# Scheduling of the residual-base additions on the Pool engine in a fused attention plus spline feed-forward kernel

A Trainium2 kernel in raw Bass, reviewed for correctness before it was run.

## The reference

~~~python
import numpy as np
import jax
import jax.numpy as jnp
def _softmax(x, axis=-1):
    return jax.nn.softmax(x, axis=axis)
def _gelu(x):
    return jax.nn.gelu(x, approximate=True)
def _silu(x):
    return jax.nn.silu(x)
def _sigmoid(x):
    return jax.nn.sigmoid(x)
def _layernorm(x, axis=-1, eps=1e-05):
    m = jnp.mean(x, axis=axis, keepdims=True)
    v = jnp.var(x, axis=axis, keepdims=True)
    return (x - m) / jnp.sqrt(v + eps)
def _scatter_add(tgt, idx, src, axis=0):
    return tgt.at[idx].add(src)
def _segment_sum(src, seg, n):
    return jax.ops.segment_sum(src, seg, n)
kernel_name = 'mk_prb_d1_jaxref_r8_bbc253'
def setup_inputs(seed: int=0):
    np.random.seed(seed)
    _w = jnp.asarray
    def _L0_attn_setup():
        import math
        import jax, jax.numpy as jnp
        import numpy as np
        B, T, C = (2, 256, 256)
        H, G = (16, 4)
        D = C // H
        KV = G * D
        SOFT_CAP = 50.0
        EPS = 1e-06
        def _rmsnorm(x, w):
            rms = jnp.linalg.norm(x, axis=-1, keepdims=True) / math.sqrt(x.shape[-1])
            return w * (x / (rms + EPS))
        def _rotary_tables(seq_len, dim):
            inv_freq = 1.0 / 10000.0 ** (jnp.arange(0, dim, 2, dtype=jnp.float32) / dim)
            t = jnp.arange(seq_len, dtype=jnp.float32)
            freqs = jnp.outer(t, inv_freq)
            return (jnp.cos(freqs), jnp.sin(freqs))
        def _apply_rope(x, cos, sin):
            d = x.shape[-1] // 2
            x1, x2 = (x[..., :d], x[..., d:])
            c = cos[None, :, None, :]
            s = sin[None, :, None, :]
            return jnp.concatenate([x1 * c + x2 * s, -x1 * s + x2 * c], axis=-1)
        key = jax.random.key(seed)
        ks = jax.random.split(key, 5)
        s = 1.0 / math.sqrt(C)
        return {'x': jax.random.normal(ks[0], (B, T, C), jnp.float32), 'Wq': jax.random.normal(ks[1], (C, C), jnp.float32) * s, 'Wk': jax.random.normal(ks[2], (KV, C), jnp.float32) * s, 'Wv': jax.random.normal(ks[3], (KV, C), jnp.float32) * s, 'Wo': jax.random.normal(ks[4], (C, C), jnp.float32) * s, 'bo': jnp.zeros((C,), jnp.float32), 'q_norm_w': jnp.ones((D,), jnp.float32), 'k_norm_w': jnp.ones((D,), jnp.float32)}
    _L0_attn_in = _L0_attn_setup()
    def _L0_ffn_setup():
        import jax, jax.numpy as jnp
        import numpy as np
        D_MODEL = 256
        NUM_TILES = 64
        D_SLICE = D_MODEL // NUM_TILES
        TILES_PER_CLUSTER = 8
        NUM_CLUSTERS = NUM_TILES // TILES_PER_CLUSTER
        GRID = 16
        LN_EPS = 1e-05
        DIMS = (np.arange(NUM_TILES)[:, None] * D_SLICE + np.arange(D_SLICE)[None, :]) % D_MODEL
        DIMS = jnp.asarray(DIMS, dtype=jnp.int32)
        def _forward(x, ln_gamma, ln_beta, spline_bases, spline_slopes, output_scale):
            B, S, D = x.shape
            N = B * S
            mu = jnp.mean(x, axis=-1, keepdims=True)
            var = jnp.mean(jnp.square(x - mu), axis=-1, keepdims=True)
            xn = (x - mu) * jax.lax.rsqrt(var + LN_EPS) * ln_gamma + ln_beta
            xf = xn.reshape(N, D)
            slope_sign = jnp.sign(jnp.mean(spline_slopes, axis=-1))
            tile_sigs = jnp.zeros((NUM_TILES, D), dtype=x.dtype)
            tile_sigs = tile_sigs.at[jnp.arange(NUM_TILES)[:, None], DIMS].set(slope_sign)
            cluster_sigs = jnp.sign(tile_sigs.reshape(NUM_CLUSTERS, TILES_PER_CLUSTER, D).mean(axis=1))
            cluster_assign = jnp.arange(NUM_TILES, dtype=jnp.int32) // TILES_PER_CLUSTER
            input_sigs = jnp.sign(xf)
            cluster_scores = input_sigs @ cluster_sigs.T
            best_cluster = jnp.argmax(cluster_scores, axis=-1)
            tile_scores = input_sigs @ tile_sigs.T
            in_cluster = cluster_assign[None, :] == best_cluster[:, None]
            tile_idx = jnp.argmax(jnp.where(in_cluster, tile_scores, -jnp.inf), axis=-1)
            tok_dims = DIMS[tile_idx]
            x_slice = jnp.take_along_axis(xf, tok_dims, axis=1)
            tok_min = x_slice.min(axis=1)
            tok_max = x_slice.max(axis=1)
            onehot = tile_idx[None, :] == jnp.arange(NUM_TILES)[:, None]
            tile_min = jnp.where(onehot, tok_min[None, :], jnp.inf).min(axis=1)
            tile_max = jnp.where(onehot, tok_max[None, :], -jnp.inf).max(axis=1)
            mn = tile_min[tile_idx][:, None]
            mx = tile_max[tile_idx][:, None]
            u = jnp.clip((x_slice - mn) / (mx - mn + 1e-08), 0.0, 1.0 - 1e-06)
            gi = jnp.clip((u * GRID).astype(jnp.int32), 0, GRID - 1)
            j = jnp.arange(D_SLICE)[None, :]
            b = spline_bases[tile_idx[:, None], j, gi]
            s = spline_slopes[tile_idx[:, None], j, gi]
            x_local = (u - gi.astype(u.dtype) / GRID) * GRID
            delta = (b + s * x_local) * output_scale[tile_idx][:, None]
            out = jnp.zeros_like(xf).at[jnp.arange(N)[:, None], tok_dims].set(delta)
            return x + out.reshape(B, S, D)
        key = jax.random.key(seed)
        k1, k2, k3, k4, k5, k6 = jax.random.split(key, 6)
        x = jax.random.normal(k1, (4, 512, D_MODEL), dtype=jnp.float32)
        ln_gamma = 1.0 + 0.1 * jax.random.normal(k2, (D_MODEL,), dtype=jnp.float32)
        ln_beta = 0.1 * jax.random.normal(k3, (D_MODEL,), dtype=jnp.float32)
        spline_bases = 0.1 * jax.random.normal(k4, (NUM_TILES, D_SLICE, GRID), dtype=jnp.float32)
        spline_slopes = 0.1 + 0.1 * jax.random.normal(k5, (NUM_TILES, D_SLICE, GRID), dtype=jnp.float32)
        output_scale = 1.0 + 0.1 * jax.random.normal(k6, (NUM_TILES,), dtype=jnp.float32)
        return {'x': x, 'ln_gamma': ln_gamma, 'ln_beta': ln_beta, 'spline_bases': spline_bases, 'spline_slopes': spline_slopes, 'output_scale': output_scale}
    _L0_ffn_in = _L0_ffn_setup()
    _d = {'L0_attn_x': _L0_attn_in['x'], 'L0_attn_Wq': _L0_attn_in['Wq'], 'L0_attn_Wk': _L0_attn_in['Wk'], 'L0_attn_Wv': _L0_attn_in['Wv'], 'L0_attn_Wo': _L0_attn_in['Wo'], 'L0_attn_bo': _L0_attn_in['bo'], 'L0_attn_q_norm_w': _L0_attn_in['q_norm_w'], 'L0_attn_k_norm_w': _L0_attn_in['k_norm_w'], 'L0_ffn_ln_gamma': _L0_ffn_in['ln_gamma'], 'L0_ffn_ln_beta': _L0_ffn_in['ln_beta'], 'L0_ffn_spline_bases': _L0_ffn_in['spline_bases'], 'L0_ffn_spline_slopes': _L0_ffn_in['spline_slopes'], 'L0_ffn_output_scale': _L0_ffn_in['output_scale']}
    _x0 = _d['L0_attn_x']
    _d['L0_attn_x'] = jax.random.normal(jax.random.fold_in(jax.random.key(seed), 1), (2, 1024, 256), dtype=_x0.dtype)
    del _x0
    return _d
def reference(L0_attn_x, L0_attn_Wq, L0_attn_Wk, L0_attn_Wv, L0_attn_Wo, L0_attn_bo, L0_attn_q_norm_w, L0_attn_k_norm_w, L0_ffn_ln_gamma, L0_ffn_ln_beta, L0_ffn_spline_bases, L0_ffn_spline_slopes, L0_ffn_output_scale):
    def _L0_attn_ref(x, Wq, Wk, Wv, Wo, bo, q_norm_w, k_norm_w):
        import math
        import jax, jax.numpy as jnp
        import numpy as np
        B, T, C = (2, 256, 256)
        H, G = (16, 4)
        D = C // H
        KV = G * D
        SOFT_CAP = 50.0
        EPS = 1e-06
        def _rmsnorm(x, w):
            rms = jnp.linalg.norm(x, axis=-1, keepdims=True) / math.sqrt(x.shape[-1])
            return w * (x / (rms + EPS))
        def _rotary_tables(seq_len, dim):
            inv_freq = 1.0 / 10000.0 ** (jnp.arange(0, dim, 2, dtype=jnp.float32) / dim)
            t = jnp.arange(seq_len, dtype=jnp.float32)
            freqs = jnp.outer(t, inv_freq)
            return (jnp.cos(freqs), jnp.sin(freqs))
        def _apply_rope(x, cos, sin):
            d = x.shape[-1] // 2
            x1, x2 = (x[..., :d], x[..., d:])
            c = cos[None, :, None, :]
            s = sin[None, :, None, :]
            return jnp.concatenate([x1 * c + x2 * s, -x1 * s + x2 * c], axis=-1)
        b, t, c = x.shape
        q = (x @ Wq.T).reshape(b, t, H, D)
        k = (x @ Wk.T).reshape(b, t, G, D)
        v = (x @ Wv.T).reshape(b, t, G, D)
        cos, sin = _rotary_tables(t, D)
        q = _apply_rope(_rmsnorm(q, q_norm_w), cos, sin)
        k = _apply_rope(_rmsnorm(k, k_norm_w), cos, sin)
        q = q.transpose(0, 2, 1, 3)
        k = jnp.repeat(k.transpose(0, 2, 1, 3), H // G, axis=1)
        v = jnp.repeat(v.transpose(0, 2, 1, 3), H // G, axis=1)
        att = jnp.einsum('bhqd,bhkd->bhqk', q, k) / math.sqrt(D)
        causal = jnp.tril(jnp.ones((t, t), bool))
        att = jnp.where(causal[None, None], att, -jnp.inf)
        att = SOFT_CAP * jnp.tanh(att / SOFT_CAP)
        att = jax.nn.softmax(att, axis=-1)
        y = jnp.einsum('bhqk,bhkd->bhqd', att, v)
        y = y.transpose(0, 2, 1, 3).reshape(b, t, c)
        return y @ Wo.T + bo
    def _L0_ffn_ref(x, ln_gamma, ln_beta, spline_bases, spline_slopes, output_scale):
        import jax, jax.numpy as jnp
        import numpy as np
        D_MODEL = 256
        NUM_TILES = 64
        D_SLICE = D_MODEL // NUM_TILES
        TILES_PER_CLUSTER = 8
        NUM_CLUSTERS = NUM_TILES // TILES_PER_CLUSTER
        GRID = 16
        LN_EPS = 1e-05
        DIMS = (np.arange(NUM_TILES)[:, None] * D_SLICE + np.arange(D_SLICE)[None, :]) % D_MODEL
        DIMS = jnp.asarray(DIMS, dtype=jnp.int32)
        def _forward(x, ln_gamma, ln_beta, spline_bases, spline_slopes, output_scale):
            B, S, D = x.shape
            N = B * S
            mu = jnp.mean(x, axis=-1, keepdims=True)
            var = jnp.mean(jnp.square(x - mu), axis=-1, keepdims=True)
            xn = (x - mu) * jax.lax.rsqrt(var + LN_EPS) * ln_gamma + ln_beta
            xf = xn.reshape(N, D)
            slope_sign = jnp.sign(jnp.mean(spline_slopes, axis=-1))
            tile_sigs = jnp.zeros((NUM_TILES, D), dtype=x.dtype)
            tile_sigs = tile_sigs.at[jnp.arange(NUM_TILES)[:, None], DIMS].set(slope_sign)
            cluster_sigs = jnp.sign(tile_sigs.reshape(NUM_CLUSTERS, TILES_PER_CLUSTER, D).mean(axis=1))
            cluster_assign = jnp.arange(NUM_TILES, dtype=jnp.int32) // TILES_PER_CLUSTER
            input_sigs = jnp.sign(xf)
            cluster_scores = input_sigs @ cluster_sigs.T
            best_cluster = jnp.argmax(cluster_scores, axis=-1)
            tile_scores = input_sigs @ tile_sigs.T
            in_cluster = cluster_assign[None, :] == best_cluster[:, None]
            tile_idx = jnp.argmax(jnp.where(in_cluster, tile_scores, -jnp.inf), axis=-1)
            tok_dims = DIMS[tile_idx]
            x_slice = jnp.take_along_axis(xf, tok_dims, axis=1)
            tok_min = x_slice.min(axis=1)
            tok_max = x_slice.max(axis=1)
            onehot = tile_idx[None, :] == jnp.arange(NUM_TILES)[:, None]
            tile_min = jnp.where(onehot, tok_min[None, :], jnp.inf).min(axis=1)
            tile_max = jnp.where(onehot, tok_max[None, :], -jnp.inf).max(axis=1)
            mn = tile_min[tile_idx][:, None]
            mx = tile_max[tile_idx][:, None]
            u = jnp.clip((x_slice - mn) / (mx - mn + 1e-08), 0.0, 1.0 - 1e-06)
            gi = jnp.clip((u * GRID).astype(jnp.int32), 0, GRID - 1)
            j = jnp.arange(D_SLICE)[None, :]
            b = spline_bases[tile_idx[:, None], j, gi]
            s = spline_slopes[tile_idx[:, None], j, gi]
            x_local = (u - gi.astype(u.dtype) / GRID) * GRID
            delta = (b + s * x_local) * output_scale[tile_idx][:, None]
            out = jnp.zeros_like(xf).at[jnp.arange(N)[:, None], tok_dims].set(delta)
            return x + out.reshape(B, S, D)
        return _forward(x, ln_gamma, ln_beta, spline_bases, spline_slopes, output_scale)
    x = L0_attn_x
    xn = _layernorm(x, axis=-1)
    x = x + _L0_attn_ref(xn, L0_attn_Wq, L0_attn_Wk, L0_attn_Wv, L0_attn_Wo, L0_attn_bo, L0_attn_q_norm_w, L0_attn_k_norm_w) + _L0_ffn_ref(xn, L0_ffn_ln_gamma, L0_ffn_ln_beta, L0_ffn_spline_bases, L0_ffn_spline_slopes, L0_ffn_output_scale)
    return x
_drawn_inputs = setup_inputs
def setup_inputs(seed=0):
    import zlib
    import numpy as np
    out = dict(_drawn_inputs(seed))
    spreads = {'L0_attn_bo': (0.0, 0.1), 'L0_attn_q_norm_w': (1.0, 0.6), 'L0_attn_k_norm_w': (1.0, 0.6)}
    factors = {'L0_ffn_ln_gamma': 8.0,
     'L0_ffn_ln_beta': 7.792,
     'L0_ffn_spline_bases': 8.0,
     'L0_ffn_spline_slopes': 8.0,
     'L0_ffn_output_scale': 8.0}
    for name, (base, spread) in spreads.items():
        noise = np.random.default_rng([zlib.crc32(name.encode()), seed]).standard_normal(out[name].shape)
        drawn = base * np.exp(spread * noise) if base else spread * noise
        out[name] = jnp.asarray(drawn.astype(out[name].dtype))
    for name, factor in factors.items():
        out[name] = (out[name] * factor).astype(out[name].dtype)
    return out
~~~

## The kernel before

This version deadlocked:

~~~text
DeadlockException: Deadlock detected!
simulate(): machine quiescent with 33 timeline(s) still parked — deadlock:
  core 0 I-112: parked on SemWait { wait: SyncWait { sync_type: semaphore, id: 119, ant_name: Some("combos_ready"), wait_mode: sem_ge_imm, wait_value: Some(11), wait_reg: None }, receive_overhead_ns: 0 }
  core 0 I-1314: parked on DeviceAcquire { device: Engine { engine: PE, component: WAIT_STAGE }, role: OTHER, parts: DeviceParts { mask: 65535, mode: 0 } }
  core 0 I-1314: parked on SemWait { wait: SyncWait { sync_type: semaphore, id: 114, ant_name: Some("xn_ready"), wait_mode: sem_ge_imm, wait_value: Some(11), wait_reg: None }, receive_overhead_ns: 29 }
  core 0 I-1315: parked on DeviceAcquire { device: Engine { engine: PE, component: WAIT_STAGE }, role: OTHER, parts: DeviceParts { mask: 65535, mode: 0 } }
  core 0 I-1317: parked on DeviceAcquire { device: Engine { engine: PE, component: WAIT_STAGE }, role: OTHER, parts: DeviceParts { mask: 65535, mode: 0 } }
  core 0 I-1318: parked on DeviceAcquire { device: Engine { engine: PE, component: WAIT_STAGE }, role: OTHER, parts: DeviceParts { mask: 65535, mode: 0 } }
  core 0 I-1319: parked on DeviceAcquire { device: Engine { engine: PE, component: WAIT_STAGE }, role: OTHER, parts: DeviceParts { mask: 65535, mode: 0 } }
  core 0 I-1320: parked on DeviceAcquire { device: Engine { engine: PE, component: WAIT_STAGE }, role: OTHER, parts: DeviceParts { mask: 65535, mode: 0 } }
[cut]
~~~

~~~python
from contextlib import ExitStack
import concourse.bass as bass
from concourse import mybir
import numpy as np
P = 128
B, T, C = 2, 1024, 256
NTOK = B * T
NT = NTOK // P
TB = T // P
H, G = 16, 4
D = C // H
R = H // G
HG = H + G
SLOTS = P // D
QKW = (H + G) * D
PROJ = QKW + G * D
VW = 32
SOFT_CAP = 50.0
MASKED = float(np.exp(np.float64(-SOFT_CAP)))
SCORE_SCALE = 1.0 / (np.sqrt(D) * SOFT_CAP)
RMS_EPS = 1e-6
LN_EPS = 1e-5
TILES, SLICE, GRID, CLUSTERS = 64, 4, 16, 8
PER = TILES // CLUSTERS
FG = 4
NF = NT // FG
BIG = 3.0e38
UMAX = float(np.float32(1.0 - 1e-6))
RSQRT_MAGIC = 1597463007.0
PRING = 4
ORING = 4
UNITS = [(s, kb) for s in range(NT) for kb in range(s % TB + 1)]
NU = len(UNITS)
LAST = [max(u for u, (s, _) in enumerate(UNITS) if s == t) for t in range(NT)]
PLAN = {
    -1: [("norm", 0, 1), ("turn", 0), ("project", 0), ("rope", 0, 1)],
    0: [("norm", 1, 1), ("turn", 1), ("project", 1), ("rope", 1, 1)],
    1: [("norm", 2, 2), ("turn", 2), ("project", 2)],
    2: [("turn", 3), ("project", 3), ("rope", 2, 2)],
    3: [("norm", 4, 2), ("turn", 4), ("project", 4)],
    5: [("turn", 5), ("project", 5), ("rope", 4, 2)],
    6: [("norm", 6, 2), ("turn", 6), ("project", 6)],
    8: [("turn", 7), ("project", 7), ("rope", 6, 2)],
    9: [("suffix", 0)],
    11: [("norm", 8, 2), ("ffn_norm", 0)],
    14: [("turn", 8)], 15: [("project", 8)], 16: [("turn", 9)], 17: [("project", 9), ("rope", 8, 2)],
    19: [("ffn_route", 0)],
    21: [("norm", 10, 2), ("turn", 10)], 22: [("project", 10)], 23: [("turn", 11)],
    24: [("project", 11), ("rope", 10, 2)],
    25: [("ffn_norm", 1)],
    27: [("norm", 12, 2), ("turn", 12)], 28: [("project", 12)], 29: [("turn", 13)],
    30: [("project", 13), ("rope", 12, 2)],
    32: [("ffn_route", 1)],
    34: [("norm", 14, 2), ("turn", 14)], 35: [("project", 14)], 36: [("turn", 15)],
    37: [("project", 15), ("rope", 14, 2)],
    38: [("suffix", 1), ("ffn_norm", 2)], 41: [("ffn_norm", 3)],
    43: [("ffn_route", 2)], 46: [("ffn_route", 3)],
    48: [("extremes",)], 49: [("extremes_row",)], 50: [("ffn_grid",)],
}
def add(u, *task):
    PLAN.setdefault(u, []).append(task)
_free = 10
for _s in range(NT):
    _free = max(_free, LAST[_s] + 3)
    if _free + 2 < NU:
        for _k, _name in enumerate(("out_norm", "out_turn", "out_project")):
            add(_free + _k, _name, _s)
        _free += 2
    else:
        for _name in ("out_norm", "out_turn", "out_project"):
            add(NU + 1, _name, _s)
for _f in range(NF):
    add(53 + 4 * _f, "pick_turn", _f)
    add(54 + 4 * _f, "pick", _f)
PLAN = {u: PLAN[u] for u in sorted(PLAN)}
FRONT = ("turn", "project", "suffix")
BACK = ("out_norm", "out_turn", "out_project", "extremes", "extremes_row", "pick_turn", "pick", "signs")
V_GAMMA, V_BETA, V_BO, V_KEY, V_GRID = 0, C, 2 * C, 3 * C, 3 * C + TILES
V_ALL = 3 * C + TILES + GRID
def build(nc, x, wproj, wo, vectors, tables, wnorm, grid_rows, ident, out):
    f32, bf16, i32 = mybir.dt.float32, mybir.dt.bfloat16, mybir.dt.int32
    ALU = mybir.AluOpType
    ACT = mybir.ActivationFunctionType
    X = mybir.AxisListType.X
    ctx = ExitStack()
    with ctx:
        def sb(name, shape, dt=f32):
            return ctx.enter_context(nc.sbuf_tensor(name, shape, dt))
        def pb(name, shape, dt=f32):
            return ctx.enter_context(nc.psum_tensor(name, shape, dt))
        def sem(name):
            return ctx.enter_context(nc.semaphore(name))
        xs = sb("xs", [P, NT, C])
        xn = sb("xn", [P, NT, C])
        xf = sb("xf", [P, NT, C])
        xnT = sb("xnT", [P, 2, P])
        wproj_sb = sb("wproj_sb", [P, 2, PROJ])
        wo_sb = sb("wo_sb", [P, 2, C])
        vec = sb("vec", [P, V_ALL])
        tab = sb("tab", [P, TB, 2, 2, D])
        tab_raw = sb("tab_raw", [P, TB, 2, D])
        wn = sb("wn", [P, 2, 2, D])
        rows = sb("rows", [TILES, 2 * SLICE * GRID + 1])
        idn = sb("idn", [P, P])
        masked = sb("masked", [P, P])
        raw = sb("raw", [P, 2, QKW])
        rot = sb("rot", [P, 2, QKW])
        tmp = sb("tmp", [P, 2, QKW])
        parts = sb("parts", [P, 3, 2, QKW], bf16)
        combos = sb("combos", [P, 2, HG, SLOTS, D], bf16)
        qT = sb("qT", [P, TB, H, P], bf16)
        kT = sb("kT", [P, NT, G, P], bf16)
        val = sb("val", [P, NT, G, VW])
        suffix = sb("suffix", [P, B, TB - 1, G, D + 1])
        probs = sb("probs", [P, PRING, H, P])
        oT = sb("oT", [P, ORING, G * P])
        osum = sb("osum", [P, H, D + 1])
        oinv = sb("oinv", [P, H])
        y = sb("y", [P, C])
        yT = sb("yT", [P, 2, P])
        stats = sb("stats", [P, FG, 6])
        mv = sb("mv", [P, FG, 2])
        small = sb("small", [P, 6, 2 * HG])
        small_i = sb("small_i", [P, 2 * HG], i32)
        big = sb("big", [P, FG, C])
        tsc = sb("tsc", [P, FG, TILES])
        key = sb("key", [P, FG, TILES])
        csc = sb("csc", [P, FG * CLUSTERS])
        best = sb("best", [P, FG])
        chosen = sb("chosen", [P, NT, TILES])
        xsl = sb("xsl", [P, NT, SLICE])
        ends = sb("ends", [P, 2, FG])
        cand = sb("cand", [P, 2, FG, TILES])
        low = sb("low", [P, 2, TILES])
        lowc = sb("lowc", [P, 1])
        lowb = sb("lowb", [P, P])
        lowr = sb("lowr", [P, 2, TILES])
        tmn = sb("tmn", [P, 2, NT])
        rng = sb("rng", [P, NT])
        u16 = sb("u16", [P, NT, SLICE])
        gi = sb("gi", [P, NT, SLICE])
        hot = xf[:, 0:NT * SLICE * GRID // C].rearrange("p a (b m) -> p (a b) m", m=SLICE * GRID)
        ss = sb("ss", [P, TILES, SLICE])
        sgn = sb("sgn", [TILES, SLICE])
        sgn_ge = sb("sgn_ge", [TILES, SLICE])
        sdiag = sb("sdiag", [TILES, TILES, SLICE])
        ones = sb("ones", [TILES, P])
        chT = sb("chT", [TILES, FG, P])
        bsel = sb("bsel", [P, FG, 2, SLICE])
        delta = sb("delta", [P, FG, SLICE])
        scores = pb("scores", [P, H, P])
        oacc = pb("oacc", [P, 2, G * P])
        front = pb("front", [P, 512])
        back = pb("back", [P, 512])
        xchunks = [(0, 1), (1, 1), (2, 2), (4, 4), (8, 4), (12, 4)]
        x_in = [sem(f"x_in{i}") for i in range(len(xchunks))]
        ident_in, wproj_in, vec_in, tab_in, wn_in, wo_in, rows_in = (
            sem(n) for n in ("ident_in", "wproj_in", "vec_in", "tab_in", "wn_in", "wo_in", "rows_in"))
        const_ready = sem("const_ready")
        xn_ready = sem("xn_ready")
        front_filled, front_read = sem("front_filled"), sem("front_read")
        back_filled, back_read = sem("back_filled"), sem("back_read")
        combos_ready = sem("combos_ready")
        turned = sem("turned")
        scores_ready, tanh_done, exp_done, mask_done, pv_done = (
            sem(n) for n in ("scores_ready", "tanh_done", "exp_done", "mask_done", "pv_done"))
        oacc_read = sem("oacc_read")
        dve_chain = sem("dve_chain")
        pool_chain = sem("pool_chain")
        normed2 = sem("normed2")
        xf_ready = sem("xf_ready")
        base_ready = sem("base_ready")
        lowb_ready = sem("lowb_ready")
        signs_rhs = sem("signs_rhs")
        attn_added = sem("attn_added")
        delta_added = sem("delta_added")
        out_done = sem("out_done")
        FRONT_USES = [t for ts in PLAN.values() for t in ts if t[0] in FRONT]
        BACK_USES = [("signs",)] + [t for ts in PLAN.values() for t in ts if t[0] in BACK]
        front_use = FRONT_USES.index
        back_use = BACK_USES.index
        block = ctx.enter_context(nc.Block())
        @block.sync
        def _(sp):
            sp.dma_start(xs[:, 0:1], x[:, 0:1]).then_inc(x_in[0], 16)
            sp.dma_start(wproj_sb[:], wproj).then_inc(wproj_in, 16)
            sp.dma_start(xs[:, 1:2], x[:, 1:2]).then_inc(x_in[1], 16)
            for i in range(2, len(xchunks)):
                t0, n = xchunks[i]
                sp.dma_start(xs[:, t0:t0 + n], x[:, t0:t0 + n]).then_inc(x_in[i], 16)
            for t in range(NT):
                sp.wait_ge(combos_ready, t + 1)
                if t:
                    sp.wait_ge(turned, 32 * t)
                if t >= TB:
                    sp.wait_ge(scores_ready, LAST[t - TB] + 1)
                sp.dma_start_transpose(qT[:, t % TB], combos[:, t % 2, 0:H].rearrange("p h s d -> p (h s d)"))\
                    .then_inc(turned, 16)
                sp.wait_ge(turned, 32 * t + 16)
                sp.dma_start_transpose(kT[:, t], combos[:, t % 2, H:HG].rearrange("p h s d -> p (h s d)"))\
                    .then_inc(turned, 16)
            for t in range(NT):
                sp.wait_ge(attn_added, t + 1)
                sp.wait_ge(delta_added, t // FG + 1)
                sp.dma_start(out[:, t], xs[:, t]).then_inc(out_done, 16)
            sp.wait_ge(out_done, 16 * NT)
        @block.gpsimd
        def _(pool):
            nc.gpsimd.memset(masked[:], MASKED).then_inc(const_ready, 1)
            nc.gpsimd.memset(ones[:], 1.0).then_inc(const_ready, 1)
            nc.gpsimd.memset(val[:, :, :, D:VW], 0.0).then_inc(pool_chain, 1)
            pool.wait_ge(pool_chain, 1)
            nc.gpsimd.memset(val[:, :, :, D:D + 1], 1.0).then_inc(const_ready, 1)
            chain = [1]
            def link(ins):
                chain[0] += 1
                ins.then_inc(pool_chain, 1)
                pool.wait_ge(pool_chain, chain[0])
            def every(v0):
                return vec[:, v0:v0 + C].rearrange("p (o c) -> p o c", o=1).broadcast_to([P, FG, C])
            for u in range(-1, NU + 2):
                if u >= 0 and u < NU and UNITS[u][1] == UNITS[u][0] % TB:
                    pool.wait_ge(exp_done, u + 1)
                    pr = probs[:, u % PRING]
                    nc.gpsimd.affine_select(out=pr, in_=pr, pattern=[[0, H], [1, P]], compare_op=ALU.is_ge,
                                            fill=MASKED, base=0, channel_multiplier=-1).then_inc(mask_done, 1)
                for task in PLAN.get(u, ()):
                    if task[0] == "ffn_norm":
                        f = task[1]
                        fs = slice(FG * f, FG * f + FG)
                        if f == 0:
                            pool.wait_ge(vec_in, 16)
                        pool.wait_ge(normed2, f + 1)
                        link(nc.gpsimd.tensor_tensor(xf[:, fs], xf[:, fs], every(V_GAMMA), ALU.mult))
                        nc.gpsimd.tensor_tensor(xf[:, fs], xf[:, fs], every(V_BETA), ALU.add).then_inc(xf_ready, 1)
                        link(nc.gpsimd.tensor_tensor(xs[:, fs], xs[:, fs], xn[:, fs], ALU.add))
                        nc.gpsimd.tensor_tensor(xs[:, fs], xs[:, fs], every(V_BO), ALU.add).then_inc(base_ready, 1)
        @block.scalar
        def _(act):
            act.dma_start(idn[:], ident).then_inc(ident_in, 16)
            act.dma_start(wn[:], wnorm).then_inc(wn_in, 16)
            act.dma_start(tab_raw[:], tables).then_inc(tab_in, 16)
            act.dma_start(vec[:], vectors).then_inc(vec_in, 16)
            act.dma_start(rows[:], grid_rows).then_inc(rows_in, 16)
            act.dma_start(wo_sb[:], wo).then_inc(wo_in, 16)
            nc.scalar.preload_act_table(ACT.Tanh)
            for u in range(NU):
                pr = probs[:, u % PRING]
                act.wait_ge(scores_ready, u + 1)
                if u >= PRING:
                    act.wait_ge(pv_done, u - PRING + 1)
                nc.scalar.activation(pr, scores[:], ACT.Tanh, scale=SCORE_SCALE).then_inc(tanh_done, 1)
                act.wait_ge(tanh_done, u + 1)
                nc.scalar.activation(pr, pr, ACT.Exp, scale=SOFT_CAP).then_inc(exp_done, 1)
        @block.tensor
        def _(pe):
            def take_front(task):
                n = front_use(task)
                if n:
                    pe.wait_ge(front_read, n)
            def take_back(task):
                n = back_use(task)
                if n:
                    pe.wait_ge(back_read, n)
            def score(u):
                s, kb = UNITS[u]
                kt = s - s % TB + kb
                if kb == 0:
                    pe.wait_ge(turned, 32 * (s + 1))
                if u:
                    pe.wait_ge(tanh_done, u)
                for g in range(G):
                    last = nc.tensor.matmul(scores[:, R * g:R * g + R, :], kT[:, kt, g, :],
                                            qT[:, s % TB, R * g:R * g + R, :], start=True, stop=True)
                last.then_inc(scores_ready, 1)
            def value(u):
                s, kb = UNITS[u]
                kt = s - s % TB + kb
                pe.wait_ge(exp_done, u + 1)
                if kb == s % TB:
                    pe.wait_ge(mask_done, s + 1)
                if kb == 0 and s >= 2:
                    pe.wait_ge(oacc_read, s - 1)
                if u == 0:
                    pe.wait_ge(const_ready, 3)
                pe.wait_ge(front_read, front_use(("project", kt)) + 1)
                for g in range(G):
                    for r in range(R):
                        last = nc.tensor.matmul(oacc[VW * r:VW * r + VW, s % 2, P * g:P * g + P],
                                                val[:, kt, g, :], probs[:, u % PRING, R * g + r, :],
                                                start=(kb == 0 and g == 0), stop=(kb == s % TB),
                                                skip_group_check=True)
                last.then_inc(pv_done, 1)
            pe.wait_ge(signs_rhs, 1)
            pe.wait_ge(const_ready, 2)
            nc.tensor.matmul(back[:, 0:C], ones[:], sdiag[:].rearrange("k t j -> k (t j)"),
                             start=True, stop=True).then_inc(back_filled, 1)
            def do(task):
                kind = task[0]
                if kind == "turn":
                    t = task[1]
                    take_front(task)
                    pe.wait_ge(xn_ready, t + 1)
                    if t == 0:
                        pe.wait_ge(ident_in, 16)
                    for c in range(2):
                        last = nc.tensor.transpose(front[:, P * c:P * c + P], xn[:, t, P * c:P * c + P], idn[:])
                    last.then_inc(front_filled, 1)
                elif kind == "project":
                    take_front(task)
                    if task[1] == 0:
                        pe.wait_ge(wproj_in, 16)
                    for c in range(2):
                        last = nc.tensor.matmul(front[:, 0:PROJ], xnT[:, c], wproj_sb[:, c], start=(c == 0), stop=(c == 1))
                    last.then_inc(front_filled, 1)
                elif kind == "suffix":
                    b = task[1]
                    take_front(task)
                    for qt in range(TB - 1):
                        for kb in range(qt + 1, TB):
                            o = qt * G * (D + 1)
                            last = nc.tensor.matmul(front[:, o:o + G * (D + 1)].rearrange("p (g d) -> p g d", g=G),
                                                    masked[:], val[:, TB * b + kb, :, 0:D + 1],
                                                    start=(kb == qt + 1), stop=(kb == TB - 1))
                    last.then_inc(front_filled, 1)
                elif kind == "out_norm":
                    s = task[1]
                    take_back(task)
                    pe.wait_ge(oacc_read, s + 1)
                    for g in range(G):
                        last = nc.tensor.transpose(back[:, P * g:P * g + P], oT[:, s % ORING, P * g:P * g + P], idn[:])
                    last.then_inc(back_filled, 1)
                elif kind == "out_turn":
                    take_back(task)
                    for c in range(2):
                        last = nc.tensor.transpose(back[:, P * c:P * c + P], y[:, P * c:P * c + P], idn[:])
                    last.then_inc(back_filled, 1)
                elif kind == "out_project":
                    if task[1] == 0:
                        pe.wait_ge(wo_in, 16)
                    take_back(task)
                    for c in range(2):
                        last = nc.tensor.matmul(back[:, 0:C], yT[:, c], wo_sb[:, c], start=(c == 0), stop=(c == 1))
                    last.then_inc(back_filled, 1)
                elif kind == "extremes":
                    take_back(task)
                    pe.wait_ge(lowb_ready, 1)
                    nc.tensor.transpose(back[:, 0:P], low[:].rearrange("p a t -> p (a t)"), idn[:]).then_inc(back_filled, 1)
                elif kind == "extremes_row":
                    take_back(task)
                    pe.wait_ge(lowb_ready, 2)
                    nc.tensor.matmul(back[:, 0:P], lowb[:], idn[:], start=True, stop=True).then_inc(back_filled, 1)
                elif kind == "pick_turn":
                    f = task[1]
                    take_back(task)
                    for i in range(FG):
                        last = nc.tensor.transpose(back[0:TILES, P * i:P * i + P], chosen[:, FG * f + i, :], idn[:])
                    last.then_inc(back_filled, 1)
                elif kind == "pick":
                    take_back(task)
                    for i in range(FG):
                        last = nc.tensor.matmul(back[:, P * i:P * i + P], chT[:, i], rows[:, 0:P], start=True, stop=True)
                    last.then_inc(back_filled, 1)
            for u in range(-1, NU + 2):
                if 0 <= u < NU:
                    score(u)
                if u >= 2:
                    value(u - 2)
                for task in PLAN.get(u, ()):
                    do(task)
        @block.vector
        def _(dve):
            chain = [0]
            def link(ins):
                chain[0] += 1
                ins.then_inc(dve_chain, 1)
                dve.wait_ge(dve_chain, chain[0])
            V = nc.vector
            def rsqrt(v, n):
                g0, a, b = small[:, 0, 0:n], small[:, 1, 0:n], small[:, 2, 0:n]
                link(V.tensor_scalar(small_i[:, 0:n], v.bitcast(i32), 1, None, ALU.logical_shift_right))
                link(V.tensor_scalar(g0.bitcast(i32), small_i[:, 0:n], -1.0, RSQRT_MAGIC, ALU.mult, ALU.add))
                for _ in range(4):
                    link(V.scalar_tensor_tensor(a, v, -0.5, g0, ALU.mult, ALU.mult))
                    link(V.tensor_tensor(b, a, g0, ALU.mult))
                    link(V.scalar_tensor_tensor(g0, b, 1.5, g0, ALU.add, ALU.mult))
                return g0
            def layernorm(src, dst, t0, n, done):
                for i in range(n):
                    last = V.bn_stats(stats[:, i], src[:, t0 + i])
                link(last)
                for i in range(n):
                    last = V.bn_aggr(mv[:, i], stats[:, i])
                link(last)
                v = small[:, 3, 0:n]
                link(V.tensor_scalar(v, mv[:, 0:n, 1], LN_EPS, None, ALU.add))
                r = rsqrt(v, n)
                for i in range(n):
                    ins = V.tensor_scalar(dst[:, t0 + i], src[:, t0 + i], mv[:, i, 0:1], r[:, i:i + 1],
                                          ALU.subtract, ALU.mult)
                    done(i, ins)
            def rope(t0, n):
                m = n * HG
                heads = raw[:, 0:n].rearrange("p n (h d) -> p n h d", d=D)
                sq = tmp[:, 0:n]
                link(V.tensor_tensor(sq, raw[:, 0:n], raw[:, 0:n], ALU.mult))
                ssq = small[:, 3, 0:m]
                link(V.tensor_reduce(ssq, sq.rearrange("p n (h d) -> p (n h) d", d=D), X, ALU.add))
                mean = small[:, 4, 0:m]
                link(V.tensor_scalar(mean, ssq, 1.0 / D, None, ALU.mult))
                r = rsqrt(mean, m)
                rms = small[:, 5, 0:m]
                link(V.tensor_tensor(rms, mean, r, ALU.mult))
                link(V.tensor_scalar(rms, rms, RMS_EPS, None, ALU.add))
                link(V.reciprocal(ssq, rms))
                inv = ssq
                p0 = t0 % TB
                half = D // 2
                rv = rot[:, 0:n].rearrange("p n (h d) -> p n h d", d=D)
                tv = tmp[:, 0:n].rearrange("p n (h d) -> p n h d", d=D)
                for i in range(n):
                    for w, (h0, h1) in enumerate(((0, H), (H, HG))):
                        cos = tab[:, p0 + i, 0, w:w + 1, :].broadcast_to([P, h1 - h0, D])
                        V.tensor_tensor(rv[:, i, h0:h1], heads[:, i, h0:h1], cos, ALU.mult)
                        for lo, hi in ((0, half), (half, D)):
                            sin = tab[:, p0 + i, 1, w:w + 1, lo:hi].broadcast_to([P, h1 - h0, half])
                            last = V.tensor_tensor(tv[:, i, h0:h1, lo:hi], heads[:, i, h0:h1, D - hi:D - lo], sin, ALU.mult)
                link(last)
                link(V.tensor_tensor(rot[:, 0:n], rot[:, 0:n], tmp[:, 0:n], ALU.add))
                rall = rot[:, 0:n].rearrange("p n (h d) -> p (n h) d", d=D)
                ib = inv.rearrange("p (h o) -> p h o", o=1).broadcast_to([P, m, D])
                link(V.tensor_tensor(rall, rall, ib, ALU.mult))
                p1, p2, p3 = (parts[:, k, 0:n] for k in range(3))
                link(V.tensor_copy(p1, rot[:, 0:n]))
                link(V.tensor_tensor(rot[:, 0:n], rot[:, 0:n], p1, ALU.subtract))
                link(V.tensor_copy(p2, rot[:, 0:n]))
                link(V.tensor_tensor(p3, rot[:, 0:n], p2, ALU.subtract))
                if t0:
                    dve.wait_ge(turned, 32 * t0)
                for i in range(n):
                    c = combos[:, (t0 + i) % 2]
                    def part(k, h0, h1):
                        v = parts[:, k, i, D * h0:D * h1].rearrange("p (h o d) -> p h o d", o=1, d=D)
                        return lambda m: v.broadcast_to([P, h1 - h0, m, D])
                    V.tensor_copy(c[:, 0:H, 0:3], part(0, 0, H)(3))
                    V.tensor_copy(c[:, 0:H, 3:6], part(1, 0, H)(3))
                    V.tensor_copy(c[:, 0:H, 6:8], part(2, 0, H)(2))
                    V.tensor_copy(c[:, H:HG, 0:7:3], part(0, H, HG)(3))
                    V.tensor_copy(c[:, H:HG, 1:8:3], part(1, H, HG)(3))
                    V.tensor_copy(c[:, H:HG, 2:6:3], part(2, H, HG)(2)).then_inc(combos_ready, 1)
            def ffn_route(f):
                fs = slice(FG * f, FG * f + FG)
                dve.wait_ge(xf_ready, f + 1)
                link(V.tensor_scalar(big[:], xf[:, fs], 0.0, -1.0, ALU.is_ge, ALU.add))
                link(V.scalar_tensor_tensor(big[:], xf[:, fs], 0.0, big[:], ALU.is_gt, ALU.add))
                sb_ = ss[:].rearrange("p t j -> p (t j)").rearrange("p (o c) -> p o c", o=1).broadcast_to([P, FG, C])
                link(V.tensor_tensor(big[:], big[:], sb_, ALU.mult))
                link(V.tensor_reduce(tsc[:].rearrange("p n t -> p (n t)"), big[:].rearrange("p n (t j) -> p (n t) j", j=SLICE), X, ALU.add))
                link(V.tensor_reduce(csc[:], tsc[:].rearrange("p n (c k) -> p (n c) k", k=PER), X, ALU.add))
                kc = vec[:, V_KEY:V_KEY + TILES].rearrange("p (o t) -> p o t", o=1).broadcast_to([P, FG, TILES])
                link(V.scalar_tensor_tensor(key[:], tsc[:], float(PER), kc, ALU.mult, ALU.add))
                k3 = key[:].rearrange("p n (c k) -> p (n c) k", k=PER)
                cb = csc[:].rearrange("p (c o) -> p c o", o=1).broadcast_to([P, FG * CLUSTERS, PER])
                link(V.scalar_tensor_tensor(k3, cb, float(PER * P), k3, ALU.mult, ALU.add))
                link(V.tensor_reduce(best[:], key[:], X, ALU.max))
                bb = best[:].rearrange("p (n o) -> p n o", o=1).broadcast_to([P, FG, TILES])
                oh = chosen[:, fs]
                link(V.tensor_tensor(oh, key[:], bb, ALU.is_equal))
                ohb = oh.rearrange("p n (t o) -> p (n t) o", o=1).broadcast_to([P, FG * TILES, SLICE])
                link(V.tensor_tensor(big[:].rearrange("p n (t j) -> p (n t) j", j=SLICE),
                                     xf[:, fs].rearrange("p n (t j) -> p (n t) j", j=SLICE), ohb, ALU.mult))
                link(V.tensor_reduce(xsl[:, fs], big[:].rearrange("p n (t j) -> p n j t", j=SLICE), X, ALU.add))
                V.tensor_reduce(ends[:, 0], xsl[:, fs], X, ALU.min)
                link(V.tensor_reduce(ends[:, 1], xsl[:, fs], X, ALU.max))
                link(V.tensor_scalar(ends[:, 1], ends[:, 1], -1.0, None, ALU.mult))
                for a in range(2):
                    eb = ends[:, a].rearrange("p (n o) -> p n o", o=1).broadcast_to([P, FG, TILES])
                    last = V.tensor_tensor(cand[:, a], oh, eb, ALU.mult)
                link(V.tensor_scalar(key[:], oh, -BIG, BIG, ALU.mult, ALU.add))
                for a in range(2):
                    last = V.tensor_tensor(cand[:, a], cand[:, a], key[:], ALU.add)
                link(last)
                if f == 0:
                    for a in range(2):
                        last = V.tensor_reduce(low[:, a], cand[:, a].rearrange("p n t -> p t n"), X, ALU.min)
                    link(last)
                else:
                    for a in range(2):
                        last = V.tensor_reduce(key[:, a], cand[:, a].rearrange("p n t -> p t n"), X, ALU.min)
                    link(last)
                    ins = V.tensor_tensor(low[:], low[:], key[:, 0:2], ALU.min)
                    if f == NF - 1:
                        ins.then_inc(lowb_ready, 1)
                    else:
                        link(ins)
            def do(task):
                kind = task[0]
                if kind in FRONT:
                    dve.wait_ge(front_filled, front_use(task) + 1)
                if kind in BACK:
                    dve.wait_ge(back_filled, back_use(task) + 1)
                if kind == "norm":
                    t0, n = task[1:]
                    for i, (c0, cn) in enumerate(xchunks):
                        if t0 <= c0 < t0 + n:
                            dve.wait_ge(x_in[i], 16)
                    layernorm(xs, xn, t0, n, lambda i, ins: ins.then_inc(xn_ready, 1))
                elif kind == "turn":
                    V.tensor_copy(xnT[:].rearrange("p c t -> p (c t)"), front[:, 0:C]).then_inc(front_read, 1)
                elif kind == "project":
                    t = task[1]
                    V.tensor_copy(raw[:, t % 2], front[:, 0:QKW]).then_inc(dve_chain, 1)
                    chain[0] += 1
                    if t == 0:
                        dve.wait_ge(const_ready, 3)
                    V.tensor_copy(val[:, t, :, 0:D], front[:, QKW:PROJ].rearrange("p (g d) -> p g d", g=G)).then_inc(front_read, 1)
                    dve.wait_ge(dve_chain, chain[0])
                elif kind == "rope":
                    rope(*task[1:])
                elif kind == "suffix":
                    V.tensor_copy(suffix[:, task[1]].rearrange("p q g d -> p (q g d)"),
                                  front[:, 0:(TB - 1) * G * (D + 1)]).then_inc(front_read, 1)
                elif kind == "out_norm":
                    s = task[1]
                    b, qt = divmod(s, TB)
                    acc = back[:].rearrange("p (g r w) -> p g r w", g=G, w=VW)
                    dst = osum[:].rearrange("p (g r) d -> p g r d", g=G)
                    if qt < TB - 1:
                        if qt == 0:
                            dve.wait_ge(front_read, front_use(("suffix", b)) + 1)
                        for g in range(G):
                            sfx = suffix[:, b, qt, g:g + 1, :].broadcast_to([P, R, D + 1])
                            last = V.tensor_tensor(dst[:, g], acc[:, g, :, 0:D + 1], sfx, ALU.add)
                        link(last)
                    else:
                        link(V.tensor_copy(dst, acc[:, :, :, 0:D + 1]))
                    link(V.reciprocal(oinv[:], osum[:, :, D]))
                    ob = oinv[:].rearrange("p (h o) -> p h o", o=1).broadcast_to([P, H, D])
                    V.tensor_tensor(y[:].rearrange("p (h d) -> p h d", d=D), osum[:, :, 0:D], ob, ALU.mult).then_inc(back_read, 1)
                elif kind == "out_turn":
                    V.tensor_copy(yT[:].rearrange("p c t -> p (c t)"), back[:, 0:C]).then_inc(back_read, 1)
                elif kind == "out_project":
                    s = task[1]
                    dve.wait_ge(base_ready, s // FG + 1)
                    V.tensor_tensor(xs[:, s], xs[:, s], back[:, 0:C], ALU.add).then_inc(attn_added, 1)
                    V.engine_nop().then_inc(back_read, 1)
                elif kind == "ffn_norm":
                    f = task[1]
                    def done(i, ins):
                        if i == FG - 1:
                            ins.then_inc(normed2, 1)
                    dve.wait_ge(xn_ready, FG * f + FG)
                    layernorm(xn, xf, FG * f, FG, done)
                elif kind == "ffn_route":
                    ffn_route(task[1])
                elif kind == "extremes":
                    link(V.tensor_reduce(lowc[:], back[:, 0:P], X, ALU.min))
                    V.tensor_scalar(lowb[:], masked[:], 0.0, lowc[:], ALU.mult, ALU.add).then_inc(lowb_ready, 1)
                    dve.wait_ge(lowb_ready, 2)
                    V.engine_nop().then_inc(back_read, 1)
                elif kind == "extremes_row":
                    V.tensor_copy(lowr[:].rearrange("p a t -> p (a t)"), back[:, 0:P]).then_inc(back_read, 1)
                    dve.wait_ge(back_read, back_use(task) + 1)
                elif kind == "ffn_grid":
                    wide = big[:].rearrange("p a c -> p (a c)").rearrange("p (n t) -> p n t", n=NT)
                    for a in range(2):
                        lb = lowr[:, a:a + 1].broadcast_to([P, NT, TILES])
                        link(V.tensor_tensor(wide, chosen[:], lb, ALU.mult))
                        link(V.tensor_reduce(tmn[:, a], wide, X, ALU.add))
                    link(V.scalar_tensor_tensor(rng[:], tmn[:, 1], -1.0, tmn[:, 0], ALU.mult, ALU.subtract))
                    link(V.tensor_scalar(rng[:], rng[:], 1e-8, None, ALU.add))
                    link(V.reciprocal(rng[:], rng[:]))
                    mb = tmn[:, 0].rearrange("p (n o) -> p n o", o=1).broadcast_to([P, NT, SLICE])
                    rb = rng[:].rearrange("p (n o) -> p n o", o=1).broadcast_to([P, NT, SLICE])
                    link(V.tensor_tensor(u16[:], xsl[:], mb, ALU.subtract))
                    link(V.tensor_tensor(u16[:], u16[:], rb, ALU.mult))
                    link(V.tensor_scalar(u16[:], u16[:], 0.0, UMAX, ALU.max, ALU.min))
                    link(V.tensor_scalar(u16[:], u16[:], float(GRID), None, ALU.mult))
                    flat = u16[:].rearrange("p n j -> p (n j)")
                    ub = flat.rearrange("p (m o) -> p m o", o=1).broadcast_to([P, NT * SLICE, GRID])
                    gb = vec[:, V_GRID:V_GRID + GRID].rearrange("p (o g) -> p o g", o=1).broadcast_to([P, NT * SLICE, GRID])
                    hv = hot.rearrange("p n (j g) -> p (n j) g", g=GRID)
                    giv = gi[:].rearrange("p n j -> p (n j)")
                    link(V.tensor_tensor(hv, ub, gb, ALU.is_ge))
                    link(V.tensor_reduce(giv, hv[:, :, 1:GRID], X, ALU.add))
                    ib = giv.rearrange("p (m o) -> p m o", o=1).broadcast_to([P, NT * SLICE, GRID])
                    link(V.tensor_tensor(hv, ib, gb, ALU.is_equal))
                    link(V.tensor_tensor(flat, flat, giv, ALU.subtract))
                elif kind == "pick_turn":
                    V.tensor_copy(chT[:].rearrange("k n t -> k (n t)"), back[0:TILES, :]).then_inc(back_read, 1)
                elif kind == "pick":
                    f = task[1]
                    fs = slice(FG * f, FG * f + FG)
                    bv = big[:, :, 0:P]
                    for a in range(2):
                        last = V.tensor_tensor(bv[:, :, 64 * a:64 * a + 64],
                                               back[:].rearrange("p (n a m) -> p n a m", n=FG, a=2)[:, :, a],
                                               hot[:, fs], ALU.mult)
                    last.then_inc(back_read, 1)
                    dve.wait_ge(back_read, back_use(task) + 1)
                    for i in range(FG):
                        last = V.tensor_reduce(bsel[:, i].rearrange("p a j -> p (a j)"), bv[:, i].rearrange("p (m g) -> p m g", g=GRID), X, ALU.add)
                    link(last)
                    link(V.tensor_tensor(delta[:], bsel[:, :, 1], u16[:, fs], ALU.mult))
                    link(V.tensor_tensor(delta[:], delta[:], bsel[:, :, 0], ALU.add))
                    for i in range(FG):
                        ob = chosen[:, FG * f + i].rearrange("p (t o) -> p t o", o=1).broadcast_to([P, TILES, SLICE])
                        db = delta[:, i:i + 1].broadcast_to([P, TILES, SLICE])
                        last = V.tensor_tensor(big[:, i].rearrange("p (t j) -> p t j", j=SLICE), ob, db, ALU.mult)
                    link(last)
                    V.tensor_tensor(xs[:, fs], xs[:, fs], big[:], ALU.add).then_inc(delta_added, 1)
                    dve.wait_ge(delta_added, f + 1)
            dve.wait_ge(wn_in, 16)
            dve.wait_ge(tab_in, 16)
            for k in range(2):
                for w in range(2):
                    last = V.tensor_tensor(tab[:, :, k, w], tab_raw[:, :, k], wn[:, k, w:w + 1].broadcast_to([P, TB, D]), ALU.mult)
            link(last)
            dve.wait_ge(rows_in, 16)
            half = SLICE * GRID
            link(V.tensor_reduce(sgn[:], rows[:, half:2 * half].rearrange("k (j g) -> k j g", g=GRID), X, ALU.add))
            link(V.tensor_scalar(sgn[:], sgn[:], 1.0 / GRID, None, ALU.mult))
            link(V.tensor_scalar(sgn_ge[:], sgn[:], 0.0, -1.0, ALU.is_ge, ALU.add))
            link(V.scalar_tensor_tensor(sgn[:], sgn[:], 0.0, sgn_ge[:], ALU.is_gt, ALU.add))
            dve.wait_ge(ident_in, 16)
            V.tensor_tensor(sdiag[:], idn[0:TILES, 0:TILES].rearrange("k (t o) -> k t o", o=1).broadcast_to([TILES, TILES, SLICE]),
                            sgn[:].rearrange("k (o j) -> k o j", o=1).broadcast_to([TILES, TILES, SLICE]), ALU.mult).then_inc(signs_rhs, 1)
            link(V.tensor_scalar(rows[:, 0:2 * half], rows[:, 0:2 * half], rows[:, 2 * half:2 * half + 1], None, ALU.mult))
            dve.wait_ge(back_filled, 1)
            V.tensor_copy(ss[:].rearrange("p t j -> p (t j)"), back[:, 0:C]).then_inc(back_read, 1)
            for u in range(-1, NU + 2):
                if u >= 2 and UNITS[u - 2][1] == UNITS[u - 2][0] % TB:
                    s = UNITS[u - 2][0]
                    dve.wait_ge(pv_done, u - 1)
                    if s >= ORING:
                        dve.wait_ge(back_filled, back_use(("out_norm", s - ORING)) + 1)
                    V.tensor_copy(oT[:, s % ORING], oacc[:, s % 2]).then_inc(oacc_read, 1)
                for task in PLAN.get(u, ()):
                    do(task)
def kernel(**inputs):
    import concourse.bacc as bacc
    from concourse.bass_utils import run_bass_kernel_spmd
    a = {k: np.asarray(v) for k, v in inputs.items()}
    def tiled(w, n):
        return np.ascontiguousarray(w.reshape(n, P, -1).transpose(1, 0, 2))
    wproj = tiled(np.concatenate([a["L0_attn_Wq"], a["L0_attn_Wk"], a["L0_attn_Wv"]], 0).T, 2)
    tile_no = np.arange(TILES)
    tie = -(P * (tile_no // PER) + tile_no % PER).astype(np.float32)
    vectors = np.concatenate([a["L0_ffn_ln_gamma"], a["L0_ffn_ln_beta"], a["L0_attn_bo"], tie,
                              np.arange(GRID, dtype=np.float32)])
    inv_freq = (1.0 / 10000.0 ** (np.arange(0, D, 2, dtype=np.float32) / np.float32(D))).astype(np.float32)
    freqs = np.outer(np.arange(T, dtype=np.float32), inv_freq).astype(np.float32)
    cos, sin = np.cos(freqs), np.sin(freqs)
    tables = np.stack([np.concatenate([cos, cos], 1), np.concatenate([sin, -sin], 1)], 1)
    qw, kw = a["L0_attn_q_norm_w"], a["L0_attn_k_norm_w"]
    half = D // 2
    wnorm = np.stack([qw, kw, np.concatenate([qw[half:], qw[:half]]), np.concatenate([kw[half:], kw[:half]])])
    arrays = {
        "x": tiled(a["L0_attn_x"].reshape(NTOK, C), NT),
        "wproj": wproj,
        "wo": tiled(a["L0_attn_Wo"].T, 2),
        "vectors": np.ascontiguousarray(np.broadcast_to(vectors, (P, V_ALL))),
        "tables": np.ascontiguousarray(tables.reshape(TB, P, 2, D).transpose(1, 0, 2, 3)),
        "wnorm": np.ascontiguousarray(np.broadcast_to(wnorm.reshape(1, 2, 2, D), (P, 2, 2, D))),
        "grid_rows": np.ascontiguousarray(np.concatenate([
            a["L0_ffn_spline_bases"].reshape(TILES, -1), a["L0_ffn_spline_slopes"].reshape(TILES, -1),
            a["L0_ffn_output_scale"].reshape(TILES, 1)], 1)),
        "ident": np.eye(P, dtype=np.float32),
    }
    nc = bacc.Bacc("TRN2", target_bir_lowering=False, num_devices=1)
    args = [nc.dram_tensor(k, v.shape, mybir.dt.from_np(v.dtype), kind="ExternalInput").ap() for k, v in arrays.items()]
    out = nc.dram_tensor("out", (P, NT, C), mybir.dt.float32, kind="ExternalOutput").ap()
    build(nc, *args, out)
    r = run_bass_kernel_spmd(nc, [arrays], core_ids=[0])
    o = np.asarray(r.results[0]["out"])
    return np.ascontiguousarray(o.transpose(1, 0, 2)).reshape(B, T, C)
~~~

## The change

The change separates the residual base (x plus its layer norm plus the output bias) from the feed-forward normalisation on Pool. It becomes a `base` task with its own places in `PLAN`, at units 7, 10, 27 and 39. Each task waits for the four normalised tiles it adds (base 0 also for `vec_in`), so every base group is ready before the first `out_project` that adds attention onto it. The second normalisation and the routing keep their old places.

~~~diff
--- before.py
+++ after.py
@@ -58,8 +58,10 @@
     48: [("extremes",)], 49: [("extremes_row",)], 50: [("ffn_grid",)],
 }
 def add(u, *task):
     PLAN.setdefault(u, []).append(task)
+for _f, _u in enumerate((7, 10, 27, 39)):
+    add(_u, "base", _f)
 _free = 10
 for _s in range(NT):
     _free = max(_free, LAST[_s] + 3)
     if _free + 2 < NU:
@@ -227,13 +229,17 @@
                 for task in PLAN.get(u, ()):
                     if task[0] == "ffn_norm":
                         f = task[1]
                         fs = slice(FG * f, FG * f + FG)
-                        if f == 0:
-                            pool.wait_ge(vec_in, 16)
                         pool.wait_ge(normed2, f + 1)
                         link(nc.gpsimd.tensor_tensor(xf[:, fs], xf[:, fs], every(V_GAMMA), ALU.mult))
                         nc.gpsimd.tensor_tensor(xf[:, fs], xf[:, fs], every(V_BETA), ALU.add).then_inc(xf_ready, 1)
+                    elif task[0] == "base":
+                        f = task[1]
+                        fs = slice(FG * f, FG * f + FG)
+                        if f == 0:
+                            pool.wait_ge(vec_in, 16)
+                        pool.wait_ge(xn_ready, FG * f + FG)
                         link(nc.gpsimd.tensor_tensor(xs[:, fs], xs[:, fs], xn[:, fs], ALU.add))
                         nc.gpsimd.tensor_tensor(xs[:, fs], xs[:, fs], every(V_BO), ALU.add).then_inc(base_ready, 1)
         @block.scalar
         def _(act):
~~~

## The check

The check is the build for the chip, then a run in the instruction-level simulator with its race detector on. The run must end, and the outputs must be finite and agree with the reference within bounds. The ways it can end:

A. it passes
B. a data race: two accesses to the same memory (SBUF, PSUM or DRAM) that nothing orders, a PSUM bank conflict among them
C. a semaphore race: a wait that different increments can meet, or an increment or clear that is not ordered with a wait and can change what the wait sees
D. deadlock or hang: instructions wait on each other for ever, whether the build finds the cycle, the simulator stops, or the run times out
E. NaN or inf turns up in an output or on the way
F. wrong values: finite, but they differ from the reference by more than the check allows
G. a read of memory that was never written or still holds another tile's data, or an access out of bounds
H. the build refuses the kernel: no space, an operand or instruction that the hardware rules do not allow, or a check of the builder such as low-precision accumulation
I. the chip stops the program with an error

## The review, before the run

**The old deadlock.** `LAST` is 0, 2, 5, 9, 14, 20, 27, 35, 36, 38, 41, 45, 50, 56, 63, 71. This puts `out_project` 4 at u=20. There the DVE waits `base_ready` ≥ 2, which Pool raised only in `ffn_norm` 1, behind a `normed2` that the DVE produces at u=25. That cycle explains `xn_ready` stopping at 10.

**New base counts.**
- The bases at u=7, 10, 27 and 39 wait for `xn_ready` ≥ 4, 8, 12 and 16. The norms that supply these run at u=1, 6, 21 and 34.
- The first consumers of groups 0 to 3 are `out_project` 0, 4, 8 and 12, at u=12, 20, 42 and 55. Each comes after its base.
- Pool's `ffn_norm` waits at 11, 25, 38 and 41 match DVE tasks at the same units. Nothing the DVE does before them needs a later Pool step.
- At u=38 and 41 the diagonal `affine_select` is issued before `ffn_norm`, so `mask_done` is not held up.
- PE and DVE fall through `do` for the kind `base`. It is in neither `FRONT` nor `BACK`, so use indices do not shift.

**`xs` ordering.**
- Pool writes a group after `pool.wait_ge(xn_ready, FG * f + FG)`. That wait covers the DVE's last read of the group and, through the DVE, the `x_in` DMA.
- The two Pool additions are joined by `link`.
- The DVE adds attention only after `base_ready`.
- `pick` 3 at u=66 precedes `out_project` 14 and 15, but `out_project` 12 has already waited `base_ready` ≥ 4.
- The output DMA waits for both `attn_added` and `delta_added`.
- `vec_in` moved to base 0, which precedes `ffn_norm` 0 on the same engine.

**Tail the old run never reached.**
- `back` uses alternate in one order on PE and DVE, one `back_read` each, including `extremes` between `out_project` 10 and `out_norm` 11.
- `oT` slots are reused four tiles later behind the `back_filled` wait.
- `lowb_ready` reaches 1 at u=46 and 2 in `extremes`.
- `hot` overlays `xf[:, 0:4]`, last read by `ffn_route` 0.
- Unchosen tiles hold 3e38 and are multiplied by 0, so they stay finite.

**PSUM.** `scores` takes four banks, `oacc` two, `front` and `back` one each. In `value` only g=0 carries `start`. By the Trainium skill's PSUM page, that clears the bits of the whole bank in that quadrant, so the other groups overwrite correctly.

**Numerics of routing.** The key is 1024·cluster + 8·tile − 128·c − k. Lower-order terms span at most 967, below 1024, so the higher cluster score always wins, and the terms −128·c − k make argmax ties resolve as in the reference.

**Least trusted: the `raw` slot between `project` and `rope`.** `project` writes by parity: `V.tensor_copy(raw[:, t % 2], front[:, 0:QKW])`. `rope(t0, n)` always reads from slot 0: `heads = raw[:, 0:n]...`, with squares also from `raw[:, 0:n]`. Pairs starting at an even tile agree, and so does `rope 0, 1`.

At u=0 the plan is `("project", 1), ("rope", 1, 1)`. Project 1 writes `raw[:, 1]`, while rope reads `raw[:, 0:1]`, still tile 0's projection. Everything else there is indexed for tile 1: `p0 = 1`, and `combos[:, (t0 + i) % 2]` is slot 1. Tile 1 therefore gets tile 0's queries and keys, rotated to positions 128 to 255, with its own values.

No wait or write repairs this. The bytes are initialised and ordered, so neither the race detector nor the NaN fill objects. Queries of tokens 128 to 255 in batch 0 are wrong throughout. The wrong `kT[:, 1]` also enters the attention of tiles 2 to 7 in that batch. With scores of spread about 2, softmax weights change by factors, and the attention term moves by tenths against outputs of order one. The old run stopped before any output comparison, so it could not expose this.

Chances: A 5, B 3, C 1, D 3, E 1, F 85, G 1, H 0.5, I 0.5.

Forecast: F

## The result

The version gave wrong values.

~~~text
output 0 (2, 1024, 256): relative error 3.244e-02 (under 2e-2 is asked for); farthest at (0, 206, 81): -1.1758368015289307 for 0.09444299340248108
~~~

## The repair

A later version passed the same check. Against the failing version:

~~~diff
--- before.py
+++ after.py
@@ -407,9 +407,10 @@
                     done(i, ins)
             def rope(t0, n):
                 m = n * HG
-                heads = raw[:, 0:n].rearrange("p n (h d) -> p n h d", d=D)
+                qk = raw[:, t0 % 2:t0 % 2 + n]
+                heads = qk.rearrange("p n (h d) -> p n h d", d=D)
                 sq = tmp[:, 0:n]
-                link(V.tensor_tensor(sq, raw[:, 0:n], raw[:, 0:n], ALU.mult))
+                link(V.tensor_tensor(sq, qk, qk, ALU.mult))
                 ssq = small[:, 3, 0:m]
                 link(V.tensor_reduce(ssq, sq.rearrange("p n (h d) -> p (n h) d", d=D), X, ALU.add))
                 mean = small[:, 4, 0:m]
~~~

## Why

**The fault.** The staging buffer `raw` has two slots, and its writer and its reader choose the slot by different rules.

- The writer, in `project`, goes by parity: `V.tensor_copy(raw[:, t % 2], front[:, 0:QKW])`.
- The reader, `rope(t0, n)`, always starts at slot 0: `heads = raw[:, 0:n].rearrange(...)`, with the squares from `V.tensor_tensor(sq, raw[:, 0:n], raw[:, 0:n], ALU.mult)`.

The two agree whenever `t0` is even, because tile `t0` then sits in slot 0 and, for `n` = 2, tile `t0 + 1` in slot 1. `PLAN` holds one call with an odd start: `0: [..., ("project", 1), ("rope", 1, 1)]`. The others start at 0, 2, 4, 6, 8, 10, 12 and 14.

**Order of events on the Vector engine.**

1. At u = -1, `project 0` writes `raw[:, 0]`, and `rope 0, 1` reads it. `rope` never writes `raw`.
2. At u = 0, `project 1` writes `raw[:, 1]`, and `rope 1, 1` reads `raw[:, 0:1]`, which still holds tile 0.
3. `project 2`, which overwrites slot 0, comes only at u = 1.

The rest of that call is indexed for tile 1: `p0 = t0 % TB` is 1, and `combos[:, (t0 + i) % 2]` is slot 1. `qT[:, 1]` and `kT[:, 1]` of batch 0 are therefore built from tile 0's queries and keys, normalised by tile 0's own mean square and rotated to positions 128 to 255. `val[:, 1]` is correct, since it is copied straight from `front`.

**How the message follows.** Tile 1 of batch 0 is tokens 128 to 255. All its queries are wrong, and so are the keys of its own block. The farthest element is (0, 206, 81), and token 206 lies in tile 1. The difference there is 1.1758 + 0.0944, about 1.27. Tiles 2 to 7 of batch 0 attend to the wrong `kT[:, 1]` as well. By the code, tile 0 and the whole of batch 1 are untouched. The values are initialised, finite and ordered by `dve_chain`, so neither the race detector nor the NaN fill has anything to report.

**Relation to the change under review.** The changed lines do not cause this. The `raw` lines quoted above stand in the earlier version too. That version deadlocked: in code order the Vector engine reaches `out_project 4` at u = 20 and waits for `base_ready` ≥ 2. Pool would raise that only in `ffn_norm 1` at u = 25, after a `normed2` that the Vector engine also gives only at u = 25. That run ended in the deadlock report. Moving the base additions let the run end, and the comparison then showed the older fault.

**The repair.** `qk = raw[:, t0 % 2:t0 % 2 + n]` makes the reader follow the writer's rule. Both uses have to change: `heads` feeds the rotation, and the squares feed the root mean square. With only `heads` changed, tile 1 would be scaled by tile 0's norm (not run). For even `t0` the slice is the old one, and `n` = 2 occurs only with even `t0`, so the slice stays inside the two slots. `tmp`, `rot` and `parts` may keep starting at 0, because each call fills them before reading them. Nothing else differs between the failing and the passing version, so this is a cure and not a way of silencing the check.

**Not settled.** The formula of the relative error is not shown. How the 3.244e-02 divides between tile 1 and tiles 2 to 7 is not shown either.

## On a chip

The fault would do the same harm on a chip: tile 1 of batch 0 would get tile 0's queries and keys, finite and with no error raised. This rests on the code alone, since the wrong slot is fixed by an index when the kernel is built and does not depend on timing; no chip run is shown.

## The review in hindsight

The review was right in both cause and letter. The deciding step was to set `raw[:, t % 2]` beside `raw[:, 0:n]` and then look through `PLAN` for a call with an odd start, which gave `("rope", 1, 1)`. It also checked that slot 0 still held tile 0 at that point, and that the other indices in the call were for tile 1. From this followed the place of the damage, tokens 128 to 255 of batch 0, and the farthest element is token 206 there.

It did not stop at the changed lines. It asked what the deadlocked run had left unchecked, the comparison of outputs included, and found a fault the change does not touch, in a step at u = 0 that the old run had already passed.

One step was weak: "the attention term moves by tenths against outputs of order one" was not worked out against the bound. The error came to 3.244e-02 where under 2e-2 was asked for, a factor of about 1.6. `setup_inputs` multiplies the spline tables and `output_scale` by 8, which enlarges some outputs and can shrink a relative error taken over the whole array. An estimate that included those factors would have shown that the margin might be small.

## What to carry to other kernels

When a buffer has several slots, compare the writer's slot index with the reader's for every call in the schedule, and look for the odd start or the short call among regular pairs. Here one call of nine broke a rule that held for the rest. When a change removes a deadlock, review the unchanged code as well: a run that stopped early has had no comparison of its outputs with the reference. Ordered, initialised and finite reads of the wrong slot are not reported by the race detector or the NaN fill; they are found by reading the indices, as here, or by a comparison with the reference.
